# A change to a kernel

A Trainium2 kernel in Tile for eight cores. Each change is traced through the code before it is run; then its result is given, and at the end why.

## The inputs

From the reference program:

~~~python
kernel_name = 'mk_recurrent_d1_jaxref_r4_dee1c3'
_drawn_inputs = setup_float32
def setup_float32(seed: int=0):
    np.random.seed(seed)
    _w = jnp.asarray
    def _L0_attn_setup():
        import jax, jax.numpy as jnp
        import numpy as np
        B, S, H = (4, 512, 512)
        key = jax.random.key(0)
        k1, k2, k3 = jax.random.split(key, 3)
        xav_qkv = float(np.sqrt(6.0 / (H + 3 * H)))
        xav_out = float(np.sqrt(6.0 / (H + H)))
        return {'hidden_states': jax.random.normal(k1, (B, S, H), dtype=jnp.float32), 'w_qkv': jax.random.uniform(k2, (3 * H, H), minval=-xav_qkv, maxval=xav_qkv, dtype=jnp.float32), 'b_qkv': jnp.zeros((3 * H,), dtype=jnp.float32), 'w_out': jax.random.uniform(k3, (H, H), minval=-xav_out, maxval=xav_out, dtype=jnp.float32), 'b_out': jnp.zeros((H,), dtype=jnp.float32)}
    _L0_attn_in = _L0_attn_setup()
    def _L0_ffn_setup():
        import jax, jax.numpy as jnp
        import numpy as np
        TOP_K = 2
        EPS = 1e-06
        key = jax.random.key(0)
        ks = jax.random.split(key, 5)
        B, S, D, E = (4, 512, 512, 8)
        sd = 1.0 / np.sqrt(D)
        return {'x': jax.random.normal(ks[0], (B, S, D), jnp.float32), 'router_w': jax.random.normal(ks[1], (D, E), jnp.float32) * sd, 'router_b': jnp.zeros((E,), jnp.float32), 'expert_w': jax.random.normal(ks[2], (E, D, D), jnp.float32) * sd, 'expert_b': jnp.zeros((E, D), jnp.float32), 'proj_w': jax.random.normal(ks[3], (D, D), jnp.float32) * sd, 'proj_b': jnp.zeros((D,), jnp.float32), 'norm_w': jnp.ones((D,), jnp.float32)}
    _L0_ffn_in = _L0_ffn_setup()
    _d = {'L0_attn_hidden_states': _L0_attn_in['hidden_states'], 'L0_attn_w_qkv': _L0_attn_in['w_qkv'], 'L0_attn_b_qkv': _L0_attn_in['b_qkv'], 'L0_attn_w_out': _L0_attn_in['w_out'], 'L0_attn_b_out': _L0_attn_in['b_out'], 'L0_ffn_router_w': _L0_ffn_in['router_w'], 'L0_ffn_router_b': _L0_ffn_in['router_b'], 'L0_ffn_expert_w': _L0_ffn_in['expert_w'], 'L0_ffn_expert_b': _L0_ffn_in['expert_b'], 'L0_ffn_proj_w': _L0_ffn_in['proj_w'], 'L0_ffn_proj_b': _L0_ffn_in['proj_b'], 'L0_ffn_norm_w': _L0_ffn_in['norm_w']}
    _x0 = _d['L0_attn_hidden_states']
    _d['L0_attn_hidden_states'] = jax.random.normal(jax.random.fold_in(jax.random.key(0), 1), (2, 1024, 512), dtype=_x0.dtype)
    del _x0
    return _d
def setup_float32(seed=0):
    import zlib
    import numpy as np
    out = dict(_drawn_inputs(seed))
    spreads = {'L0_attn_b_qkv': (0.0, 0.1),
     'L0_attn_b_out': (0.0, 0.1),
     'L0_ffn_router_b': (0.0, 0.446),
     'L0_ffn_expert_b': (0.0, 0.8),
     'L0_ffn_proj_b': (0.0, 0.387),
     'L0_ffn_norm_w': (1.0, 0.2)}
    factors = {}
    for name, (base, spread) in spreads.items():
        noise = np.random.default_rng([zlib.crc32(name.encode()), seed]).standard_normal(out[name].shape)
        drawn = base * np.exp(spread * noise) if base else spread * noise
        out[name] = jnp.asarray(drawn.astype(out[name].dtype))
    for name, factor in factors.items():
        out[name] = (out[name] * factor).astype(out[name].dtype)
    return out
def setup_inputs():
    return {k: jnp.asarray(v).astype(jnp.bfloat16) for k, v in setup_float32(0).items()}
~~~

## The kernel

This version passes the check below. Lines that stand in the diff are not repeated here, as marked.

~~~python
import concourse.bass as bass
from concourse import mybir
from concourse.libnrt import (
    PhysicalAddress,
    get_dma_mask_from_physical,
    logical_to_physical_core_id,
)
from concourse.kernels.custom_comms.operand import DstId, remote_transfer
BF = mybir.dt.bfloat16
F32 = mybir.dt.float32
U32 = mybir.dt.uint32
U16 = mybir.dt.uint16
I32 = mybir.dt.int32
ENG = mybir.EngineType
WHY = "counts and prefix sums over the 512 (token, choice) slots of this core"
ACT = mybir.ActivationFunctionType
ALU = mybir.AluOpType
AX = mybir.AxisListType
GROUPS = [list(range(8))]
SC = 1.0 / (512.0 ** 0.5)
def input_shard_spec():
    return {"L0_attn_hidden_states": ("core_a", None, None)}
def send_to_rank0(tc, cc, sem, src, dst_of):
    for arm in tc.SwitchCoreId([mybir.EngineType.Pool], n=128):
        first = arm.logical - arm.logical % 8
        rank = arm.logical % 8
        phys = [logical_to_physical_core_id(first + r, 0, trn_type="TRN2") for r in range(8)]
        masks = [get_dma_mask_from_physical(p, phys[0]) for p in phys]
        pa = PhysicalAddress.from_phys(phys[0])
        if rank == 0:
            cc.wait_entry_barrier(synchronizes=[])
            cc.wait_inc(sem, sum(bin(m).count("1") for m in masks[1:]), acquire=[dst_of(r) for r in range(1, 8)])
        else:
            cc.remote_dma_fused([
                remote_transfer(
                    dst_ids=[DstId(rid=pa.rid, pnc=pa.pnc)],
                    dma_engine_mask=masks[rank],
                    remote_sem=sem.sem,
                    src=src,
                    dst=dst_of(rank),
                )
            ])
def kernel(tc, ins, outs):
    nc = tc.nc
    x = ins["L0_attn_hidden_states"][:, :, :]
    wqkv = ins["L0_attn_w_qkv"][:, :]
    bqkv = ins["L0_attn_b_qkv"][:]
    wo = ins["L0_attn_w_out"][:, :]
    bo = ins["L0_attn_b_out"][:]
    rw = ins["L0_ffn_router_w"][:, :]
    rb = ins["L0_ffn_router_b"][:]
    ew = ins["L0_ffn_expert_w"][:, :, :]
    eb = ins["L0_ffn_expert_b"][:, :]
    pw = ins["L0_ffn_proj_w"][:, :]
    pb = ins["L0_ffn_proj_b"][:]
    nw = ins["L0_ffn_norm_w"][:]
    out = outs[0][:, :, :]
# ... lines 58 to 66 stand in the diff
            uid[0] += 1
# ... lines 68 to 75 stand in the diff
        rbt = ct([128, 8], BF, "rbt")
        xt = [ct([128, 2, 512], BF, f"xt{s}") for s in range(4)]
        xr = x.flatten_outer_dims().rearrange("(s p n) d -> s p n d", p=128, n=2)
        ewt = [ct([128, 4, 512], BF, f"ew{e}") for e in range(8)]
        wqT = ct([128, 4, 512], BF, "wqT")
        wvT = ct([128, 4, 512], BF, "wvT")
        woT = ct([128, 4, 512], BF, "woT")
        wkn = ct([128, 4, 512], BF, "wkn")
        pwt = ct([128, 4, 512], BF, "pwt")
        bor = ct([1, 512], BF, "bor")
        pbt = ct([128, 512], BF, "pbt")
        nwt = ct([128, 512], BF, "nwt")
        def lde(e):
            nc.sync.dma_start(out=ewt[e][:], in_=ew[e].rearrange("(c p) f -> p c f", p=128))
        with tc.manual_schedule():
            nc.scalar.dma_start(out=vrows[:], in_=bqkv.rearrange("(c p) -> c p", p=128))
            nc.scalar.dma_start(out=rwt[:], in_=rw.rearrange("(c p) e -> p c e", p=128))
# ... lines 93 to 105 stand in the diff
            nc.gpsimd.memset(onesq[:], 1.0)
            upper = ct([128, 128], BF, "upper")
            nc.gpsimd.affine_select(
                out=upper[:], in_=onesq[:, 0:128], compare_op=ALU.is_gt, fill=0.0, base=0,
                pattern=[[1, 128]], channel_multiplier=-1)
            def iota(shape, name, pattern, cm):
                t = ct(shape, F32, name)
# ... lines 113 to 120 stand in the diff
            plo = ct([128, 2], F32, "plo")
            ploi = ct([128, 2], I32, "ploi")
# ... lines 123 to 146 stand in the diff
            for t, v in ((pbt, pb), (nwt, nw)):
                nc.sync.dma_start(out=t[:], in_=v.unsqueeze(0).broadcast_to([128, 512]))
            nc.sync.dma_start(out=bor[:], in_=bo.unsqueeze(0))
            nc.sync.dma_start_transpose(out=wvT[:], in_=wqkv[1024:1536, :])
# ... lines 151 to 160 stand in the diff
                nc.vector.bn_stats(st[:], xt[0][:, n, :])
                mv = ct([128, 2], F32, "mv")
                nc.vector.bn_aggr(mv[:], st[:])
                ve = ct([128, 1], F32, "ve")
                nc.vector.tensor_scalar(ve[:], mv[:, 1:2], 1e-5, None, op0=ALU.add)
                rstd = ct([128, 1], F32, "rstd")
                nc.gpsimd.tensor_tensor(rstd[:], ve[:], nhalf[:, 0:1], op=ALU.pow)
                mvs.append(mv)
# ... lines 169 to 178 stand in the diff
                for n in range(2):
                    st = ct([128, 6], F32, "st")
                    nc.vector.bn_stats(st[:], xt[s][:, n, :])
                    sts.append(st)
                for n in range(2):
                    nc.vector.bn_aggr(mv[:, n, :], sts[n][:])
                ve = ct([128, 2], F32, "ve")
# ... lines 186 to 216 stand in the diff
            mi = ct([128, 2, 8], U32, "mi")
            for n in range(2):
# ... lines 219 to 316 stand in the diff
                sme = ct([128, 1], F32, "sme")
                nc.scalar.activation(pe[:], p[:].rearrange("p a b -> p (a b)"), ACT.Exp, bias=nm[:], scale=SC, accum_out=sme[:])
                return pe, sme
            def normal(pe, sme):
                rs = ct([128, 1], F32, "rs")
                nc.vector.reciprocal(rs[:], sme[:])
                pn = ct([128, 1024], BF, "pn")
                nc.vector.tensor_scalar(pn[:], pe[:], rs[:], None, op0=ALU.mult)
# ... lines 325 to 465 stand in the diff
            t = ct([128, b - a], F32, "t")
            nc.vector.tensor_tensor(t[:], p[:], gs[n][:, a:b], op=ALU.mult)
            fin = ct([128, b - a], BF, "fin")
            nc.vector.tensor_tensor(fin[:], t[:], xt[0][:, n, a:b], op=ALU.add)
            return fin
        def store(i):
            n, a, b = pieces[i]
            with tc.If(pid == 0):
                dst = out.flatten_outer_dims().rearrange("(r p n) d -> p r n d", p=128, n=2)
                nc.sync.dma_start(out=dst[:, 0, n, a:b], in_=fins[i][:])
                nc.sync.dma_start(out=dst[:, 1:8, n, a:b], in_=every[i][:])
        tc.hold_ready_signals(GROUPS, behind=hold[0].ins)
        with tc.collective(replica_groups=GROUPS, shared_outs=[t[:] for t in every], sems=len(pieces)) as cc:
            def send(i, fin):
                send_to_rank0(tc, cc, cc.sems[i], fin[:], lambda r: every[i][:, r - 1, :])
            with tc.manual_schedule():
                f0 = outproj(*pieces[0])
            send(0, f0)
            with tc.manual_schedule():
                f1 = outproj(*pieces[1])
                f2 = outproj(*pieces[2])
            send(1, f1)
            send(2, f2)
            fins = [f0, f1, f2]
            for i in range(3):
                store(i)
~~~

## The check

Each version is built for the chip and then run in the instruction-level simulator with its race detector on. The run must end, and the outputs must be finite and agree with the reference within bounds. A version can fail by a data race, a semaphore race, a deadlock, NaN or inf, wrong values, a read of memory that it has not written, or a refusal by the build. The simulator fills memory that was never written with NaN and refuses most reads of bytes that still belong to an earlier tile. Tile gives a tile its slot at its first write; tiles of one tag take their slots in the order in which the code first writes them, while other ready work may be reordered; a deadlock over slots is found when the kernel is built.

## Change 1, to the kernel above

~~~diff
--- before.py
+++ after.py
@@ -58,9 +58,8 @@
     with (
         tc.tile_pool(name="const", bufs=1) as cp,
         tc.tile_pool(name="work", bufs=2) as wk,
-        tc.tile_pool(name="ps", bufs=2, space=bass.MemoryType.PSUM) as ps,
+        tc.tile_pool(name="ps", bufs=4, space=bass.MemoryType.PSUM) as ps,
         tc.tile_pool(name="ps2", bufs=2, space=bass.MemoryType.PSUM) as ps2,
-        tc.tile_pool(name="ps3", bufs=1, space=bass.MemoryType.PSUM) as ps3,
     ):
         uid = [0]
         def ct(shape, dt, name):
@@ -68,8 +67,8 @@
             return cp.tile(shape, dt, name=f"{name}_{uid[0]}")
         def bank(shape, dt=F32):
             return ps.tile(shape, dt, name="b", tag="b")
-        def small(shape, dt=BF):
-            return ps2.tile(shape, dt, name="s", tag="s")
+        def wide(shape=(128, 4, 256), dt=F32):
+            return ps2.tile(list(shape), dt, name="s", tag="s")
         vrows = ct([12, 128], BF, "vrows")
         ebr = ct([128, 512], BF, "ebr")
         rwt = ct([128, 4, 8], BF, "rwt")
@@ -93,13 +92,11 @@
             nc.scalar.dma_start(out=rbt[:], in_=rb.unsqueeze(0).broadcast_to([128, 8]))
             zeros = ct([128, 512], BF, "zeros")
             nc.vector.memset(zeros[:], 0.0)
-            eps = [ps3.tile([128, 2, 256], F32, name=f"eps{i}") for i in range(2)]
             ident = ct([128, 128], BF, "ident")
             nc.gpsimd.memset(ident[:], 0.0)
             nc.gpsimd.affine_select(
                 out=ident[:], in_=ident[:], compare_op=ALU.not_equal, fill=1.0, base=0,
                 pattern=[[-1, 128]], channel_multiplier=1)
-            nc.gpsimd.memset(ebr[:], 0.0)
             nhalf = ct([128, 2], F32, "nhalf")
             nc.gpsimd.memset(nhalf[:], -0.5)
             onesq = ct([128, 256], BF, "onesq")
@@ -113,8 +110,9 @@
                 nc.gpsimd.iota(t[:], pattern=pattern, base=0, channel_multiplier=cm, allow_small_or_imprecise_dtypes=True)
                 return t
             iota8 = iota([128, 8], "iota8", [[1, 8]], 0)
+            win8 = iota([128, 8], "win8", [[256, 8]], 0)
             iota32 = iota([128, 32], "iota32", [[16, 32]], 0)
-            tok = iota([128, 4], "tok", [[0, 2], [128, 2]], 1)
+            tok = iota([128, 4], "tok", [[128, 2], [0, 2]], 1)
             prt = ct([128, 1], I32, "prt")
             nc.gpsimd.iota(prt[:], pattern=[[0, 1]], base=0, channel_multiplier=1)
             qmod = iota([128, 8, 16], "qmod", [[0, 8], [1, 16]], 0)
@@ -123,24 +121,28 @@
             nc.vector.tensor_scalar(ploi[:, 0:1], prt[:], 15, None, op0=ALU.bitwise_and)
             nc.vector.tensor_scalar(ploi[:, 1:2], prt[:], 112, None, op0=ALU.bitwise_and)
             nc.vector.tensor_copy(plo[:], ploi[:])
+            win8b = ct([1, 8], BF, "win8b")
+            nc.vector.tensor_copy(win8b[:], win8[0:1, :])
             sel = ct([128, 128], BF, "sel")
             nc.vector.tensor_scalar(sel[:], qmod[:].rearrange("p a b -> p (a b)"), plo[:, 0:1], None, op0=ALU.is_equal)
             qmodb = ct([128, 128], BF, "qmodb")
             nc.vector.tensor_copy(qmodb[:], qmod[:].rearrange("p a b -> p (a b)"))
             mask8 = ct([128, 8], F32, "mask8")
             nc.vector.tensor_scalar(mask8[:], iota32[:, 0:8], plo[:, 1:2], None, op0=ALU.is_equal)
-            xg = ct([128, 2, 768, 2], BF, "xg")
-            nc.gpsimd.memset(xg[:, :, 512:768, :], 0.0)
+            xg = ct([128, 768, 4], BF, "xg")
+            idx = ct([128, 2, 34], U16, "idx")
+            nc.vector.memset(idx[:], 0)
             warm = ct([128, 2], F32, "warm")
-            nc.scalar.activation(warm[:], nhalf[:], ACT.Exp)
         for arm in tc.SwitchCoreId([ENG.SP], n=128):
             nc.sync.dma_start(out=xt[0][:], in_=xr[arm.logical % 4])
         with tc.manual_schedule():
+            nc.scalar.activation(warm[:], nhalf[:], ACT.Exp)
             nc.scalar.dma_start_transpose(out=wqT[:], in_=wqkv[0:512, :])
             pid = nc.sync.partition_id()
             for i in range(1, 4):
                 nc.sync.dma_start(out=xt[i][:], in_=xr[bass.ds((pid + i) % 4, 1), :, :, :].rearrange("s p n d -> (s p) n d"))
             nc.sync.dma_start(out=wkn[:], in_=wqkv[512:1024, :].rearrange("(c p) h -> p c h", p=128))
+            nc.gpsimd.memset(ebr[:], 0.0)
             nc.sync.dma_start(out=ebr[0:8, :], in_=eb)
             for e in range(8):
                 lde(e)
@@ -151,10 +153,11 @@
             nc.sync.dma_start(out=pwt[:], in_=pw.rearrange("(c p) f -> p c f", p=128))
             nc.sync.dma_start_transpose(out=woT[:], in_=wo[:, :])
             xn = [ct([128, 2, 512], BF, f"xn{s}") for s in range(4)]
-            xnT = [ct([128, 4, 256], BF, f"xnT{s}") for s in range(4)]
-            x0T = xnT[0]
+            xnT = [None] + [ct([128, 4, 256], BF, f"xnT{s}") for s in range(1, 4)]
+            x0q = ct([128, 256, 4], BF, "x0q")
+            dump = bank([128, 512])
             for i in range(10):
-                nc.tensor.matmul(eps[i % 2][:].rearrange("p a b -> p (a b)"), lhsT=zeros[:, 0:128], rhs=zeros[:], start=True, stop=True)
+                nc.tensor.matmul(dump[:], lhsT=zeros[:, 0:128], rhs=zeros[:], start=True, stop=True)
             mvs, rss = [], []
             for n in range(2):
                 st = ct([128, 6], F32, "st")
@@ -169,10 +172,15 @@
                 rss.append(rstd)
             for n in range(2):
                 nc.vector.tensor_scalar(xn[0][:, n, :], xt[0][:, n, :], mvs[n][:, 0:1], rss[n][:], op0=ALU.subtract, op1=ALU.mult)
-                pt = small([128, 4, 128])
+                pt = bank([128, 4, 128], BF)
                 for c in range(4):
                     nc.tensor.transpose(pt[:, c, :], xn[0][:, n, c * 128:(c + 1) * 128], ident[:])
-                (nc.scalar.copy, nc.vector.tensor_copy)[n](x0T[:, :, n * 128:(n + 1) * 128], pt[:])
+                (nc.scalar.copy, nc.vector.tensor_copy)[n](x0q[:, n * 128:(n + 1) * 128, :].rearrange("p t c -> p c t"), pt[:])
+            nc.gpsimd.memset(xg[:, 512:768, :], 0.0)
+            def x0T(c, t=slice(0, 256)):
+                return x0q[:, t, c]
+            def xT(s, c):
+                return xnT[s][:, c, :] if s else x0q[:, :, c]
             def ln_stats(s):
                 mv = ct([128, 2, 2], F32, "mv")
                 sts = []
@@ -186,31 +194,43 @@
                 nc.vector.tensor_scalar(ve[:], mv[:, :, 1], 1e-5, None, op0=ALU.add)
                 rstd = ct([128, 2], F32, "rstd")
                 nc.gpsimd.tensor_tensor(rstd[:], ve[:], nhalf[:], op=ALU.pow)
-                return mv, rstd
-            def ln_norm(s, mv, rstd):
+                return mv[:, :, 0], rstd
+            def ln_stats_act(s):
+                sm = ct([128, 2, 2], F32, "sm")
                 for n in range(2):
-                    nc.vector.tensor_scalar(xn[s][:, n, :], xt[s][:, n, :], mv[:, n, 0:1], rstd[:, n:n + 1], op0=ALU.subtract, op1=ALU.mult)
-            def ln_norm_act(s, mv, rstd):
-                nb = ct([128, 2], F32, "nb")
-                nc.vector.scalar_tensor_tensor(nb[:], mv[:, :, 0], -1.0, rstd[:], op0=ALU.mult, op1=ALU.mult)
+                    for i, f in enumerate((ACT.Identity, ACT.Square)):
+                        junk = wk.tile([128, 512], BF, name="junk")
+                        nc.scalar.activation(junk[:], xt[s][:, n, :], f, accum_out=sm[:, i, n:n + 1])
+                mean = ct([128, 2], F32, "mean")
+                nc.gpsimd.tensor_scalar(mean[:], sm[:, 0, :], 1.0 / 512, None, op0=ALU.mult)
+                m2 = ct([128, 2], F32, "m2")
+                nc.gpsimd.tensor_tensor(m2[:], mean[:], mean[:], op=ALU.mult)
+                ve = ct([128, 2], F32, "ve")
+                nc.gpsimd.tensor_scalar(ve[:], sm[:, 1, :], 1.0 / 512, 1e-5, op0=ALU.mult, op1=ALU.add)
+                vd = ct([128, 2], F32, "vd")
+                nc.gpsimd.tensor_tensor(vd[:], ve[:], m2[:], op=ALU.subtract)
+                vc = ct([128, 2], F32, "vc")
+                nc.gpsimd.tensor_scalar(vc[:], vd[:], 1e-5, None, op0=ALU.max)
+                rstd = ct([128, 2], F32, "rstd")
+                nc.gpsimd.tensor_tensor(rstd[:], vc[:], nhalf[:], op=ALU.pow)
+                return mean[:], rstd
+            def ln_norm(s, mean, rstd):
                 for n in range(2):
-                    nc.scalar.activation(xn[s][:, n, :], xt[s][:, n, :], ACT.Identity, bias=nb[:, n:n + 1], scale=rstd[:, n:n + 1])
-            def ln_transpose(s):
-                pt = small([128, 4, 256])
+                    nc.vector.tensor_scalar(xn[s][:, n, :], xt[s][:, n, :], mean[:, n:n + 1], rstd[:, n:n + 1], op0=ALU.subtract, op1=ALU.mult)
+            def ln_transpose(s, copy):
+                pt = bank([128, 4, 256], BF)
                 for n in range(2):
                     for c in range(4):
                         nc.tensor.transpose(pt[:, c, n * 128:(n + 1) * 128], xn[s][:, n, c * 128:(c + 1) * 128], ident[:])
-                nc.scalar.copy(xnT[s][:], pt[:])
+                copy(xnT[s][:], pt[:])
             plg = bank([128, 2, 8])
             for n in range(2):
                 for c in range(4):
-                    nc.tensor.matmul(plg[:, n, :], lhsT=x0T[:, c, n * 128:(n + 1) * 128], rhs=rwt[:, c, :], start=c == 0, stop=c == 3)
+                    nc.tensor.matmul(plg[:, n, :], lhsT=x0T(c, slice(n * 128, (n + 1) * 128)), rhs=rwt[:, c, :], start=c == 0, stop=c == 3)
             pv = bank([128, 12], BF)
             nc.tensor.transpose(pv[:], vrows[:], ident[:12, :12])
             vcol = ct([128, 12], F32, "vcol")
             nc.vector.tensor_copy(vcol[:], pv[:])
-            xpair = ct([128, 2, 256, 2], BF, "xpair")
-            nc.gpsimd.tensor_copy(xpair[:].rearrange("p h t j -> p h j t"), x0T[:].rearrange("p (h j) t -> p h j t", j=2))
             lg = ct([128, 2, 8], F32, "lg")
             nc.vector.tensor_tensor(lg[:], plg[:], rbt[:].unsqueeze(1).broadcast_to([128, 2, 8]), op=ALU.add)
             m8 = ct([128, 2, 8], F32, "m8")
@@ -219,98 +239,95 @@
                 nc.vector.max(m8[:, n, :], lg[:, n, :])
             for n in range(2):
                 nc.vector.max_index(mi[:, n, :], m8[:, n, :], lg[:, n, :])
-            dd = ct([128, 2], F32, "dd")
-            nc.vector.tensor_tensor(dd[:], m8[:, :, 0], m8[:, :, 1], op=ALU.subtract)
             mif = ct([128, 2, 2], F32, "mif")
-            nc.vector.tensor_copy(mif[:].rearrange("p k n -> p n k"), mi[:, :, 0:2])
-            eg = mif[:].rearrange("p k n -> p (k n)").unsqueeze(2).broadcast_to([128, 4, 8])
+            nc.vector.tensor_copy(mif[:], mi[:, :, 0:2])
+            eg = mif[:].rearrange("p n k -> p (n k)").unsqueeze(2).broadcast_to([128, 4, 8])
             i8 = iota8[:].unsqueeze(1).broadcast_to([128, 4, 8])
             oh = ct([128, 2, 4, 8], BF, "oh")
             nc.vector.tensor_tensor(oh[:, 0], i8, eg, op=ALU.is_equal)
             nc.vector.tensor_tensor(oh[:, 1], i8, eg, op=ALU.is_gt)
-            mv1, rstd1 = ln_stats(1)
-            nb1 = None
+            dd = ct([128, 2], F32, "dd")
+            nc.vector.tensor_tensor(dd[:], m8[:, :, 0], m8[:, :, 1], op=ALU.subtract)
+            a1 = ln_stats_act(1)
             qT = ct([128, 4, 256], BF, "qT")
             for o in range(4):
                 p = bank([128, 256])
                 for c in range(4):
-                    nc.tensor.matmul(p[:], lhsT=wqT[:, c, o * 128:(o + 1) * 128], rhs=x0T[:, c, :], start=c == 0, stop=c == 3)
+                    nc.tensor.matmul(p[:], lhsT=wqT[:, c, o * 128:(o + 1) * 128], rhs=x0T(c), start=c == 0, stop=c == 3)
                 nc.scalar.activation(qT[:, o, :], p[:], ACT.Identity, bias=vcol[:, o:o + 1])
             th = ct([128, 2], F32, "th")
             nc.scalar.activation(th[:], dd[:], ACT.Tanh, scale=0.5)
-            psl = small([128, 4, 8], F32)
+            psl = bank([128, 2, 4, 8])
             ones128 = onesq[:, 0:128]
-            nc.tensor.matmul(psl[:], lhsT=upper[:], rhs=oh[:, 0], start=True, stop=False, skip_group_check=True)
+            oh0 = oh[:, 0:1]
+            nc.tensor.matmul(psl[:], lhsT=upper[:], rhs=oh0.broadcast_to([128, 2, 4, 8]), start=True, stop=False, skip_group_check=True)
             for g in range(3):
-                nc.tensor.matmul(psl[:, g + 1:4, :], lhsT=ones128, rhs=oh[:, 0, g:g + 1, :].broadcast_to([128, 3 - g, 8]), start=False, stop=False, skip_group_check=True)
+                for i in range(2):
+                    nc.tensor.matmul(psl[:, i, g + 1:4, :], lhsT=ones128, rhs=oh[:, 0, g:g + 1, :].broadcast_to([128, 3 - g, 8]), start=False, stop=False, skip_group_check=True)
             for g in range(4):
-                nc.tensor.matmul(psl[:], lhsT=ones128, rhs=oh[:, 1, g:g + 1, :].broadcast_to([128, 4, 8]), start=False, stop=g == 3, skip_group_check=True)
-            pme = small([1, 2, 8], F32)
+                nc.tensor.matmul(psl[:, 0], lhsT=ones128, rhs=oh[:, 1, g:g + 1, :].broadcast_to([128, 4, 8]), start=False, stop=g == 3, skip_group_check=True)
+            nc.tensor.matmul(psl[:, 1], lhsT=onesq[0:1, 0:128], rhs=win8b[0:1, :].unsqueeze(1).broadcast_to([1, 4, 8]), start=False, stop=True, skip_group_check=True)
+            pme = bank([1, 2, 8])
             for g in range(4):
                 nc.tensor.matmul(pme[:], lhsT=onesq[:, 0:1], rhs=oh[:, :, g, :], start=g == 0, stop=g == 3)
-            ln_norm_act(1, mv1, rstd1)
-            stmp = ct([128, 4, 8], F32, "stmp")
-            nc.vector.tensor_tensor(stmp[:], psl[:], oh[:, 0], op=ALU.mult)
-            slot = ct([128, 4], F32, "slot")
+            a2 = ln_stats(2)
+            ln_norm(1, *a1)
+            stmp = ct([128, 2, 4, 8], F32, "stmp")
+            nc.vector.tensor_tensor(stmp[:], psl[:], oh0.broadcast_to([128, 2, 4, 8]), op=ALU.mult)
+            slot = ct([128, 2, 4], F32, "slot")
             nc.vector.reduce_sum(slot[:], stmp[:], axis=AX.X)
-            sloti = ct([128, 4], I32, "sloti")
+            sloti = ct([128, 2, 4], I32, "sloti")
             nc.vector.tensor_copy(sloti[:], slot[:])
-            lohi = ct([128, 2, 4], I32, "lohi")
+            lohi = ct([128, 2, 2, 4], I32, "lohi")
             nc.vector.tensor_scalar(lohi[:, 0], sloti[:], 15, None, op0=ALU.bitwise_and)
-            nc.vector.tensor_scalar(lohi[:, 1], sloti[:], 496, None, op0=ALU.bitwise_and)
-            lohf = ct([128, 2, 4], F32, "lohf")
+            nc.vector.tensor_scalar(lohi[:, 1], sloti[:], 2032, None, op0=ALU.bitwise_and)
+            lohf = ct([128, 2, 2, 4], F32, "lohf")
             nc.vector.tensor_copy(lohf[:], lohi[:])
-            lo, hi = lohf[:, 0, :], lohf[:, 1, :]
             ohlo = ct([128, 4, 128], BF, "ohlo")
             for g in range(4):
-                nc.vector.tensor_scalar(ohlo[:, g, :], qmodb[:], lohf[:, 0, g:g + 1], None, op0=ALU.is_equal)
+                nc.vector.tensor_scalar(ohlo[:, g, :], qmodb[:], lohf[:, 0, 0, g:g + 1], None, op0=ALU.is_equal)
             ohhi = ct([128, 4, 32], BF, "ohhi")
-            nc.vector.tensor_tensor(ohhi[:], iota32[:].unsqueeze(1).broadcast_to([128, 4, 32]), hi.unsqueeze(2).broadcast_to([128, 4, 32]), op=ALU.is_equal)
+            nc.vector.tensor_tensor(ohhi[:], iota32[:].unsqueeze(1).broadcast_to([128, 4, 32]), lohf[:, 1, 0, :].unsqueeze(2).broadcast_to([128, 4, 32]), op=ALU.is_equal)
             tokhi = ct([128, 4, 32], BF, "tokhi")
             nc.vector.tensor_tensor(tokhi[:], ohhi[:], tok[:].unsqueeze(2).broadcast_to([128, 4, 32]), op=ALU.mult)
             back = ct([128, 2, 4, 8], BF, "back")
             m84 = mask8[:].unsqueeze(1).broadcast_to([128, 4, 8])
-            nc.vector.tensor_tensor(back[:, 0], m84, hi.unsqueeze(2).broadcast_to([128, 4, 8]), op=ALU.mult)
-            nc.vector.tensor_tensor(back[:, 1], m84, lo.unsqueeze(2).broadcast_to([128, 4, 8]), op=ALU.mult)
-            meta = ct([1, 2, 8], I32, "meta")
-            nc.vector.tensor_scalar(meta[:, 0, :], pme[:, 0, :], 1.0, None, op0=ALU.max)
-            nc.vector.tensor_copy(meta[:, 1, :], pme[:, 1, :])
-            pix = small([128, 2, 32], F32)
+            for i in range(2):
+                nc.vector.tensor_tensor(back[:, i], m84, lohf[:, i, 1, :].unsqueeze(2).broadcast_to([128, 4, 8]), op=ALU.mult)
+            pix = bank([128, 2, 32])
             for g in range(4):
                 nc.tensor.matmul(pix[:, 0, :], lhsT=ohlo[:, g, :], rhs=tokhi[:, g, :], start=g == 0, stop=g == 3, skip_group_check=True)
             for i in range(2):
                 nc.tensor.matmul(pix[:, 1, :], lhsT=sel[:], rhs=back[:, i].rearrange("p a b -> p (a b)"), start=i == 0, stop=i == 1, skip_group_check=True)
-            idx = ct([128, 2, 32], U16, "idx")
-            nc.vector.tensor_scalar(idx[:], pix[:], 2.0, None, op0=ALU.mult)
-            for h in range(2):
-                nc.gpsimd.indirect_copy(xg[:, h, 0:512, :], xpair[:, h, :, :], idx[:, 0, :], i_know_this_is_slow=True)
+            nc.vector.tensor_scalar(idx[:, :, 0:32], pix[:], 4.0, None, op0=ALU.mult)
+            nc.gpsimd.indirect_copy(xg[:, 0:512, :], x0q[:], idx[:, 0, 0:32], i_know_this_is_slow=True)
+            meta = ct([1, 2, 8], I32, "meta")
+            nc.vector.tensor_scalar(meta[:, 0, :], pme[:, 0, :], 1.0, None, op0=ALU.max)
+            nc.vector.tensor_copy(meta[:, 1, :], pme[:, 1, :])
             w = ct([128, 2, 2], F32, "w")
-            nc.vector.tensor_scalar(w[:, 0, :], th[:], 0.5, 0.5, op0=ALU.mult, op1=ALU.add)
-            nc.vector.tensor_scalar(w[:, 1, :], th[:], -0.5, 0.5, op0=ALU.mult, op1=ALU.add)
-            mv2, rstd2 = ln_stats(2)
-            ln_transpose(1)
+            nc.vector.tensor_scalar(w[:, :, 0], th[:], 0.5, 0.5, op0=ALU.mult, op1=ALU.add)
+            nc.vector.tensor_scalar(w[:, :, 1], th[:], -0.5, 0.5, op0=ALU.mult, op1=ALU.add)
+            ln_transpose(1, nc.scalar.copy)
             qpT = ct([128, 4, 256], BF, "qpT")
             for o in range(4):
                 p = bank([128, 256])
                 for c in range(4):
                     nc.tensor.matmul(p[:], lhsT=wkn[:, c, o * 128:(o + 1) * 128], rhs=qT[:, c, :], start=c == 0, stop=c == 3)
                 nc.scalar.copy(qpT[:, o, :], p[:])
-            mv3, rstd3 = ln_stats(3)
-            ln_norm(2, mv2, rstd2)
-            ln_transpose(2)
-            ln_norm(3, mv3, rstd3)
-            ln_transpose(3)
-            def score(n):
-                p = small([128, 4, 256], F32)
-                for s in range(4):
-                    for c in range(4):
-                        nc.tensor.matmul(p[:, s, :], lhsT=qpT[:, c, n * 128:(n + 1) * 128], rhs=xnT[s][:, c, :], start=c == 0, stop=c == 3)
-                return p
-            def rowmax(p):
-                mx = ct([128, 1], F32, "mx")
-                nc.vector.reduce_max(mx[:], p[:].rearrange("p a b -> p (a b)"), axis=AX.X)
+            ln_norm(2, *a2)
+            a3 = ln_stats(3)
+            ln_transpose(2, nc.scalar.copy)
+            ln_norm(3, *a3)
+            def score(p, n, s):
+                for c in range(4):
+                    nc.tensor.matmul(p[:, s, :], lhsT=qpT[:, c, n * 128:(n + 1) * 128], rhs=xT(s, c), start=c == 0, stop=c == 3)
+            def half_max(mx, p, h):
+                nc.vector.reduce_max(mx[:, h:h + 1], p[:, 2 * h:2 * h + 2, :].rearrange("p a b -> p (a b)"), axis=AX.X)
+            def negmax(mx):
+                m = ct([128, 1], F32, "m")
+                nc.vector.tensor_tensor(m[:], mx[:, 0:1], mx[:, 1:2], op=ALU.max)
                 nm = ct([128, 1], F32, "nm")
-                nc.vector.tensor_scalar(nm[:], mx[:], -SC, None, op0=ALU.mult)
+                nc.vector.tensor_scalar(nm[:], m[:], -SC, None, op0=ALU.mult)
                 return nm
             def expo(p, nm):
                 pe = ct([128, 1024], BF, "pe")
@@ -325,141 +342,165 @@
                 return pn
             pT = [ct([128, 8, 128], BF, f"pT{n}") for n in range(2)]
             def ptrans(n, pn):
-                pt = small([128, 8, 128])
+                pt = bank([128, 8, 128], BF)
                 for j in range(8):
                     nc.tensor.transpose(pt[:, j, :], pn[:, j * 128:(j + 1) * 128], ident[:])
                 nc.vector.tensor_copy(pT[n][:], pt[:])
-            xe = [ct([128, 2, 256, 2], BF, f"xe{e}") for e in range(8)]
-            sl = ct([128, 2, 768, 2], BF, "sl")
-            slb = ct([128, 2, 512, 2], BF, "slb")
-            srs = [nc.tensor.shape_register(i) for i in range(24)]
+            xe = [ct([128, 256, 4], BF, f"xe{e}") for e in range(8)]
+            sl = ct([128, 8, 256, 4], BF, "sl")
+            slb = [ct([128, 258, 4], BF, f"slb{n}") for n in range(2)]
+            pes = [nc.tensor.shape_register(i) for i in range(24)]
+            acs = [nc.scalar.shape_register(i) for i in range(16)]
+            U = (1, 1)
             def load_counts():
                 _, cnt = nc.values_load_multi_w_load_instructions(
                     meta[0:1, 0, :], engines=[ENG.PE], min_val=1, max_val=256, skip_runtime_bounds_check_because=WHY)
                 for e in range(8):
                     nc.tensor.move_shape(
-                        [srs[2 * e], srs[2 * e + 1], srs[16 + e]],
-                        [[(2, cnt[e]), (1, 1), (1, 1), (1, 1)], [(1, cnt[e]), (1, 1), (1, 1), (1, 1)], [(0, cnt[e]), (1, 1), (1, 1), (1, 1)]])
-            def load_offsets(engine):
+                        [pes[3 * e], pes[3 * e + 1], pes[3 * e + 2]],
+                        [[(4, cnt[e]), U, U, U], [(1, cnt[e]), U, U, U], [(0, cnt[e]), U, U, U]])
+            def load_counts_act():
+                _, cnt = nc.values_load_multi_w_load_instructions(
+                    meta[0:1, 0, :], engines=[ENG.Activation], min_val=1, max_val=256, skip_runtime_bounds_check_because=WHY)
+                for e in range(8):
+                    nc.scalar.move_shape(
+                        [acs[2 * e], acs[2 * e + 1]],
+                        [[(1, cnt[e]), (256, 4), U, U], [(4, cnt[e]), (1, 4), U, U]])
+            def load_offsets():
                 _, off = nc.values_load_multi_w_load_instructions(
-                    meta[0:1, 1, :], engines=[engine], min_val=0, max_val=512, skip_runtime_bounds_check_because=WHY)
+                    meta[0:1, 1, :], engines=[ENG.DVE], min_val=0, max_val=512, skip_runtime_bounds_check_because=WHY)
                 return off
             def spread(e, off):
-                nc.vector.tensor_copy(xe[e][:], xg[:, :, bass.ds(off[e], 256), :])
-            def expert(e, h, off):
-                p = eps[e % 2]
-                for j in range(2):
-                    f = 2 * h + j
-                    o = p[:, j, :].shape_from_register(srs[2 * e + 1])
-                    nc.tensor.matmul(o, lhsT=ebr[:, f * 128:(f + 1) * 128], rhs=ident[:, e:e + 1].broadcast_to([128, 256]).shape_from_register(srs[16 + e]), start=True, stop=False, skip_group_check=True)
+                nc.vector.tensor_copy(xe[e][:], xg[:, bass.ds(off[e], 256), :])
+            def expert(e):
+                p = wide()
+                for f in range(4):
+                    o = p[:, f, :].shape_from_register(pes[3 * e + 1])
+                    nc.tensor.matmul(o, lhsT=ebr[:, f * 128:(f + 1) * 128], rhs=ident[:, e:e + 1].broadcast_to([128, 256]).shape_from_register(pes[3 * e + 2]), start=True, stop=False, skip_group_check=True)
                     for c in range(4):
-                        nc.tensor.matmul(o, lhsT=ewt[e][:, c, f * 128:(f + 1) * 128], rhs=xe[e][:, c // 2, :, c % 2].shape_from_register(srs[2 * e]), start=False, stop=c == 3, skip_group_check=True)
-                nc.scalar.activation(sl[:, h, bass.ds(off[e], 256), :].rearrange("p t j -> p j t"), p[:], ACT.Silu)
-            def gather_back(h):
-                return nc.gpsimd.indirect_copy(slb[:, h, :, :], sl[:, h, 0:512, :], idx[:, 1, :], i_know_this_is_slow=True)
-            def proj(n, k):
-                p = eps[k][:].rearrange("p a b -> p (a b)") if n else bank([128, 512])[:]
-                t = slice((2 * k + n) * 128, (2 * k + n + 1) * 128)
-                for c in range(4):
-                    nc.tensor.matmul(p, lhsT=slb[:, c // 2, t, c % 2], rhs=pwt[:, c, :], start=c == 0, stop=c == 3)
-                return p
-            def yadd(n, pa, pb_):
-                u = ct([128, 512], F32, "u")
-                nc.vector.scalar_tensor_tensor(u[:], pa, w[:, 0, n:n + 1], xbs[n][:], op0=ALU.mult, op1=ALU.add)
+                        nc.tensor.matmul(o, lhsT=ewt[e][:, c, f * 128:(f + 1) * 128], rhs=xe[e][:, :, c].shape_from_register(pes[3 * e]), start=False, stop=c == 3, skip_group_check=True)
+                nc.scalar.activation(
+                    sl[:, e].rearrange("p t f -> p f t").shape_from_register(acs[2 * e + 1]),
+                    p[:].shape_from_register(acs[2 * e]), ACT.Silu)
+            def gather_back(n):
+                return nc.gpsimd.indirect_copy(
+                    slb[n][:], sl[:].rearrange("p e t f -> p (e t) f"),
+                    idx[:, 1, n * 16:n * 16 + 17], i_know_this_is_slow=True)
+            wbs = ct([128, 2, 2, 128], BF, "wbs")
+            def weights_rows():
+                wd = ct([128, 2, 2, 128], BF, "wd")
+                for n in range(2):
+                    for k in range(2):
+                        nc.gpsimd.tensor_scalar(wd[:, n, k, :], ident[:], w[:, n, k:k + 1], None, op0=ALU.mult)
+                return wd
+            def weights_rows2(wd):
+                p = bank([128, 512])
+                nc.tensor.matmul(p[:], lhsT=ones128, rhs=wd[:].rearrange("p n k t -> p (n k t)"), start=True, stop=True)
+                nc.vector.tensor_copy(wbs[:].rearrange("p n k t -> p (n k t)"), p[:])
+            cb = ct([128, 2, 128, 4], BF, "cb")
+            def combine(n):
+                tm = wk.tile([128, 2, 128, 4], BF, name="tm")
+                nc.vector.tensor_tensor(tm[:], slb[n][:, 0:256, :].rearrange("p (k t) f -> p k t f", k=2), wbs[:, n].unsqueeze(3).broadcast_to([128, 2, 128, 4]), op=ALU.mult)
+                nc.vector.tensor_tensor(cb[:, n], tm[:, 0], tm[:, 1], op=ALU.add)
+            xbs, ys, rrs, gs = {}, {}, {}, {}
+            def xbias(n):
+                xb = ct([128, 512], BF, "xb")
+                nc.gpsimd.tensor_tensor(xb[:], xn[0][:, n, :], pbt[:], op=ALU.add)
+                xbs[n] = xb
+            def proj(n):
+                p = bank([128, 512])
+                for c in range(4):
+                    nc.tensor.matmul(p[:], lhsT=cb[:, n, :, c], rhs=pwt[:, c, :], start=c == 0, stop=c == 3)
                 y = ct([128, 512], F32, "y")
-                nc.vector.scalar_tensor_tensor(y[:], pb_, w[:, 1, n:n + 1], u[:], op0=ALU.mult, op1=ALU.add)
-                return y
-            rrs, gs = {}, {}
-            def gate_square(n, y):
+                nc.vector.tensor_tensor(y[:], p[:], xbs[n][:], op=ALU.add)
+                ys[n] = y
+            def gate_square(n):
                 ss = ct([128, 1], F32, "ss")
                 junk = wk.tile([128, 512], BF, name="junk")
-                nc.scalar.activation(junk[:], y[:], ACT.Square, accum_out=ss[:])
+                nc.scalar.activation(junk[:], ys[n][:], ACT.Square, accum_out=ss[:])
                 ms = ct([128, 1], F32, "ms")
                 nc.gpsimd.tensor_scalar(ms[:], ss[:], 1.0 / 512, 1e-6, op0=ALU.mult, op1=ALU.add)
                 rr = ct([128, 1], F32, "rr")
                 nc.gpsimd.tensor_tensor(rr[:], ms[:], nhalf[:, 0:1], op=ALU.pow)
                 rrs[n] = rr
-            def gate_g(n, y):
+            def gate_g(n):
                 z = ct([128, 512], F32, "z")
-                nc.vector.scalar_tensor_tensor(z[:], y[:], rrs[n][:], nwt[:], op0=ALU.mult, op1=ALU.mult)
+                nc.vector.scalar_tensor_tensor(z[:], ys[n][:], rrs[n][:], nwt[:], op0=ALU.mult, op1=ALU.mult)
                 g = ct([128, 512], F32, "g")
                 nc.scalar.activation(g[:], z[:], ACT.Silu)
                 gs[n] = g
             cT = ct([128, 4, 256], BF, "cT")
             vT = ct([128, 4, 256], BF, "vT")
             def ctx(n, copy):
-                t = slice(n * 128, (n + 1) * 128)
-                for c in range(4):
-                    p = small([128, 128], F32)
+                p = bank([128, 4, 128])
+                for c in range(4):
                     for j in range(8):
-                        nc.tensor.matmul(p[:], lhsT=xn[j // 2][:, j % 2, c * 128:(c + 1) * 128], rhs=pT[n][:, j, :], start=j == 0, stop=j == 7)
-                    copy(cT[:, c, t], p[:])
+                        nc.tensor.matmul(p[:, c, :], lhsT=xn[j // 2][:, j % 2, c * 128:(c + 1) * 128], rhs=pT[n][:, j, :], start=j == 0, stop=j == 7)
+                copy(cT[:, :, n * 128:(n + 1) * 128], p[:])
             def values(n):
-                t = slice(n * 128, (n + 1) * 128)
+                p = bank([128, 4, 128])
                 for o in range(4):
-                    p = small([128, 128], F32)
                     for c in range(4):
-                        nc.tensor.matmul(p[:], lhsT=wvT[:, c, o * 128:(o + 1) * 128], rhs=cT[:, c, t], start=c == 0, stop=c == 3)
-                    nc.vector.tensor_scalar(vT[:, o, t], p[:], vcol[:, 8 + o:9 + o], None, op0=ALU.add)
+                        nc.tensor.matmul(p[:, o, :], lhsT=wvT[:, c, o * 128:(o + 1) * 128], rhs=cT[:, c, n * 128:(n + 1) * 128], start=c == 0, stop=c == 3)
+                nc.vector.tensor_tensor(vT[:, :, n * 128:(n + 1) * 128], p[:], vcol[:, 8:12].unsqueeze(2).broadcast_to([128, 4, 128]), op=ALU.add)
+            s0, s1 = wide(), wide()
+            mx0, mx1 = ct([128, 2], F32, "mx"), ct([128, 2], F32, "mx")
+            score(s0, 0, 0)
+            score(s0, 0, 1)
+            half_max(mx0, s0, 0)
+            ln_transpose(3, nc.scalar.copy)
+            score(s0, 0, 2)
+            score(s0, 0, 3)
+            half_max(mx0, s0, 1)
+            nm0 = negmax(mx0)
+            pe0, l0 = expo(s0, nm0)
+            for s in range(4):
+                score(s1, 1, s)
+                if s % 2:
+                    half_max(mx1, s1, s // 2)
+            nm1 = negmax(mx1)
+            pe1, l1 = expo(s1, nm1)
+            nc.scalar.activation(warm[:], nhalf[:], ACT.Silu)
+            load_counts_act()
             load_counts()
-            s0 = score(0)
-            s1 = score(1)
-            m0 = rowmax(s0)
-            pe0, l0 = expo(s0, m0)
-            m1 = rowmax(s1)
-            pe1, l1 = expo(s1, m1)
-            nc.scalar.activation(warm[:], nhalf[:], ACT.Silu)
-            offv = load_offsets(ENG.DVE)
-            offa = load_offsets(ENG.Activation)
-            spread(0, offv)
-            spread(1, offv)
-            expert(0, 0, offa)
-            expert(1, 0, offa)
+            wd = weights_rows()
+            xbias(0)
+            xbias(1)
             pn0 = normal(pe0, l0)
-            spread(2, offv)
-            spread(3, offv)
+            off = load_offsets()
+            spread(0, off)
+            spread(1, off)
+            ptrans(0, pn0)
+            expert(0)
             pn1 = normal(pe1, l1)
-            expert(2, 0, offa)
-            expert(3, 0, offa)
+            ctx(0, nc.vector.tensor_copy)
+            expert(1)
+            weights_rows2(wd)
+            spread(2, off)
+            expert(2)
+            spread(3, off)
+            ptrans(1, pn1)
+            expert(3)
             for e in range(4, 8):
-                spread(e, offv)
-            ptrans(0, pn0)
-            ptrans(1, pn1)
-            expert(4, 0, offa)
-            expert(5, 0, offa)
-            expert(6, 0, offa)
-            expert(7, 0, offa)
+                spread(e, off)
+                expert(e)
             gather_back(0)
-            xbs = []
-            for n in range(2):
-                xb = ct([128, 512], BF, "xb")
-                nc.vector.tensor_tensor(xb[:], xn[0][:, n, :], pbt[:], op=ALU.add)
-                xbs.append(xb)
-            expert(0, 1, offa)
-            expert(1, 1, offa)
-            ctx(0, nc.vector.tensor_copy)
-            expert(2, 1, offa)
-            expert(3, 1, offa)
+            hold = [gather_back(1)]
+            ctx(1, nc.scalar.copy)
             values(0)
-            expert(4, 1, offa)
-            expert(5, 1, offa)
-            ctx(1, nc.vector.tensor_copy)
-            expert(6, 1, offa)
-            expert(7, 1, offa)
-            hold = [gather_back(1)]
+            combine(0)
+            proj(0)
+            gate_square(0)
             values(1)
-            ys = {}
-            for n in range(2):
-                pa = proj(n, 0)
-                pb_ = proj(n, 1)
-                ys[n] = yadd(n, pa, pb_)
-                gate_square(n, ys[n])
-            for n in range(2):
-                gate_g(n, ys[n])
+            combine(1)
+            proj(1)
+            gate_g(0)
+            gate_square(1)
+            gate_g(1)
         pieces = [(0, 0, 512), (1, 0, 256), (1, 256, 512)]
         every = [ct([128, 7, b - a], BF, f"ev{i}") for i, (n, a, b) in enumerate(pieces)]
         def outproj(n, a, b):
-            p = small([128, b - a], F32)
+            p = bank([128, b - a])
             nc.tensor.matmul(p[:], lhsT=onesq[0:1, 0:128], rhs=bor[:, a:b], start=True, stop=False)
             for c in range(4):
                 nc.tensor.matmul(p[:], lhsT=vT[:, c, n * 128:(n + 1) * 128], rhs=woT[:, c, a:b], start=False, stop=c == 3)
~~~

### Trace

1. The hunks, in diff order.
 - Pools: `ps` goes from 2 to 4 bufs, `ps3` (`eps`) goes, `small` becomes `wide` ([128,4,256] F32, tag "s").
 - Constants: `win8`, `win8b`, reordered `tok`, `xg` as [128,768,4], `idx` as [128,2,34] with a memset; `ebr` memset and Exp warm-up moved.
 - LN: `x0q` replaces `xnT[0]` and `xpair`; `ln_stats_act` is new.
 - Routing: `psl`, `slot`, `lohi` gain a second index set.
 - Experts: all four f in one pass, ACT shape registers, `sl` as [128,8,256,4], two `slb`.
 - Combination before projection (`wbs`, `cb`); new main order; `outproj` uses `bank`.

2. PSUM space. The largest `bank` tiles are [128,4,256] BF, [128,8,128] BF, [128,4,128] F32 and [128,512] F32, each 2048 B, one bank. Four bufs take 4 banks. `wide` is 4096 B, 2 banks, times 2 bufs. The total is 8 of 8. No matmul crosses a bank: `p[:, f, :]` is 1024 B at offsets 0, 1024, 2048, 3072.

3. SBUF. Roughly, in KiB: weights and `xt` 60, `xn`/`xnT`/`x0q` 16, `xg` 6, `xe` 16, `sl` 16, `slb` 4, softmax tiles 12, `y,z,g` 12, `every` 14, `tm`/`junk` 6, the rest near 30. That is about 192, against the roughly 208 usable that the Trainium skill's SBUF page gives. The additions (`sl` +10, `tm` 4, `wbs`/`wd`/`cb` 4) are partly repaid by `u` and `xpair`. It fits.

4. Is the windowed index right? `upper` with start covers both `psl[:, 0]` and `psl[:, 1]`; the three `ones128` steps run for i=0,1 on `psl[:, i, g+1:4, :]`. Only `psl[:, 0]` gets the lesser-expert counts; `psl[:, 1]` gets `win8b` = 256·e, up to 1792, exact in BF. One start marks the bank, and later matmuls add. After `oh0` and the sum, slot 1 holds 256e + rank, at most 2047. Mask 2032 keeps bits 4 to 10; 2032 = 127·16 is exact in BF. For the compact set, below 512, 2032 and 496 agree. `lohf[:, i, 1, :]` for i=0,1 gives lo then hi, summed into `pix[:, 1, :]`. Multiplied by 4, the maximum is 8188, inside u16 and inside `sl`'s 8192 elements.

5. Group order. `mif` is now (n,k), so g = 2n+k; `tok` has pattern [[128,2],[0,2]], hence 0,0,128,128 plus the partition. Token p of group g lands at partition p%16, column 8g + p//16. `gather_back(n)` starts at column 16n, so its first 256 entries are k=0 then k=1 over 128 tokens. `combine` views `slb[n][:, 0:256, :]` as (k t), and `w[:, :, 0]`, `w[:, :, 1]` are indexed (n,k). They agree.

6. Why 258 entries with 17 columns? 17·16 = 272 ≥ 258. For n=1 the columns are 16..32; column 32 holds the memset 0, since `idx[:, :, 0:32]` is all that gets rewritten. Index 0 is expert 0, slot 0, and `op0=ALU.max` with 1.0 makes every count at least 1, so that element is written. For n=0 column 16 holds valid indices of n=1. Entries 256 and 257 are never read by `combine`.

7. Does the gather touch unwritten `sl`? ACT writes only cnt[e] slots of each 256 block. Every real index is 256e + rank with rank < cnt[e]; each token takes distinct experts, so cnt ≤ 256. The source AP covers the unwritten slots but no index selects them. `sl` has its own const slot, so no earlier tile owns those bytes. Whether the simulator inspects the whole source operand is not shown; this stays a residual risk.

8. Shape registers on ACT. Input: (1,cnt),(256,4) against p [128,4,256]. Output: (4,cnt),(1,4) against `p t f -> p f t`, strides 4 and 1. Both walk t inside f and agree. ACT reads only columns the matmuls wrote, since `pes[3 * e + 1]` limits output to the same cnt; stale PSUM in `wide` is never read. The read spans two adjacent banks, and the Trainium skill's advanced details permit several banks in one instruction. The register form for ACT is not printed elsewhere.

9. Expert inputs. `xe[e][:, :, c]` has step 4 with (4,cnt). `spread` copies `xg[off:off+256]`, at most row 767; rows 512..767 come from the moved memset and 0..511 from the gather. The gather reads `x0q`, whose element 4t+c is channel chunk c of token t, with indices 4t. Both halves n=0 and n=1 of `x0q` are written before it.

10. Slots and cycles. Tag "b" runs psl, pme, pix, ln1, qp0 …; qp0 needs psl freed by `stmp`, which needs `ln_norm(1, *a1)` on DVE, which needs ACT sums and GpSimd ops issued earlier. qp1 can take the slot of pix, freed by `idx` ahead of the two `meta` ops that free pme; `idx` needs only pix, earlier on PE. Tag "s": s0, s1, expert 0 waits for `expo(s0)`, expert 1 for `expo(s1)`, expert 7 for expert 5's Silu; ACT has these in that order. PE `ptrans(0)` waits for `pn0`, ahead of the spreads on DVE. GpSimd issues a1, a2's pow, the gather, a3's pow; no edge points back.

11. Score order: `score(s0, 0, 2)` and s=3 follow `ln_transpose(3, …)`, whose `xn[3]` comes from `ln_norm(3, *a3)`. `half_max(mx0, s0, 0)` reads bank 0 of s0 while later scores write bank 1. Groups inside one bank (`ctx`, `values`, `expert`) run to stop before the next start; a start clears bits, not data.

12. Arithmetic of the rest. `ln_stats_act` gives sumsq/512 + 1e-5 − mean², clamped at 1e-5, to the power −0.5. `wbs` is ones times diag(w), so w[t] lands on every partition. Combining before `pwt` is linear, and the bias in `xbias` is added once, unweighted. GpSimd operands (`sm`, `ident`, `w`, `xn`, `pbt`) are all SBUF. DVE broadcasts fold to at most three free dims.

13. Forecast: no fault is established. The riskiest access is the gather from partly written `sl`, closed by rank < cnt and by the zeroed column 32; the residue is builder limits on the wider `indirect_copy` and ACT shape registers. A pass is expected.

Verdict before the run: it passes the check (chance of passing: 73 in 100).

### Result

The version read memory that it had not written, or went out of bounds.

~~~text
concourse.bass_interp.WorkerFailure: Worker process crashed during simulation: 1 (exit code 1), 2 (exit code 1), 3 (exit code 1), 4 (exit code 1), 5 (exit code 1), 6 (exit code 1), 7 (exit code 1), 8 (exit code 1)
Worker 1 raised RuntimeError: Attempt to read data for sbuf tensor sl_109_598 (id: 118) accessed memory that's partially uninitialized
(The other workers' errors are in this exception's `raised`, and on stderr.)
~~~

## Trying a fix

Step 7 left this open as a residual risk. Worker 1 names `sl`: `gather_back` passes all 8·256 slots, while the ACT write through `acs[2 * e + 1]` fills only cnt[e] per expert. The whole source is checked, so the unselected slots need defined bytes before the Silus.

~~~diff
--- before.py
+++ after.py
@@ -349,4 +349,5 @@
             xe = [ct([128, 256, 4], BF, f"xe{e}") for e in range(8)]
             sl = ct([128, 8, 256, 4], BF, "sl")
+            nc.gpsimd.memset(sl[:], 0.0)
             slb = [ct([128, 258, 4], BF, f"slb{n}") for n in range(2)]
             pes = [nc.tensor.shape_register(i) for i in range(24)]
~~~

All 8192 elements per partition of `sl` become defined, and each Silu overwrites its counted slots after the memset, an order that Tile supplies. No space is added. On GpSimd the memset stands behind the first gather and the last LN power and waits for neither expert nor gather of results, so no cycle arises. The rest of the chain, from `combine` through the wider gather's values to the sends, has not been proved by the failed run. Chance of passing: 80 in 100.

The patched version was refused by the build.

~~~text
(IndirectCopy: I-521)Source Kernel "test_kernel:timed_kernel"File "kernel.py",line 303 [INTERNAL_ERROR] [NCC_IXCG864] ISA check failed - Please open a support ticket at https:/issues/new. You may also be able to obtain more information using the 'XLA_IR_DEBUG' and 'XLA_HLO_DEBUG' environment variables.
~~~

### A second try, on top of the first

The first fault appears cured: `sl` is no longer named, and another refusal shows, on `IndirectCopy` I-521. Line 303, counted through the hunk headers, is the gather of `xg[:, 0:512, :]` from `x0q`. The message does not name the failed term. Against the passing form, the indices stay 512 and the index slice stays 32 columns, but each index moves 4 elements instead of 2, and the output has 512·4 = 2048 elements instead of 1024. The likely fault is that width or that total. `gather_back` shares the slip: 258·4 = 1032. Two-wide halves of 512·2 = 1024 answer both readings, while splitting by index alone would keep the width. So `x0q`, `xg`, `xe`, `sl` and `slb` take a half dimension, and the factor on the indices goes from 4 to 2; windows, counts and early combination stay.

~~~diff
--- before.py
+++ after.py
@@ -130,5 +130,5 @@
             mask8 = ct([128, 8], F32, "mask8")
             nc.vector.tensor_scalar(mask8[:], iota32[:, 0:8], plo[:, 1:2], None, op0=ALU.is_equal)
-            xg = ct([128, 768, 4], BF, "xg")
+            xg = ct([128, 2, 768, 2], BF, "xg")
             idx = ct([128, 2, 34], U16, "idx")
             nc.vector.memset(idx[:], 0)
@@ -155,5 +155,5 @@
             xn = [ct([128, 2, 512], BF, f"xn{s}") for s in range(4)]
             xnT = [None] + [ct([128, 4, 256], BF, f"xnT{s}") for s in range(1, 4)]
-            x0q = ct([128, 256, 4], BF, "x0q")
+            x0q = ct([128, 2, 256, 2], BF, "x0q")
             dump = bank([128, 512])
             for i in range(10):
@@ -176,10 +176,10 @@
                 for c in range(4):
                     nc.tensor.transpose(pt[:, c, :], xn[0][:, n, c * 128:(c + 1) * 128], ident[:])
-                (nc.scalar.copy, nc.vector.tensor_copy)[n](x0q[:, n * 128:(n + 1) * 128, :].rearrange("p t c -> p c t"), pt[:])
-            nc.gpsimd.memset(xg[:, 512:768, :], 0.0)
+                (nc.scalar.copy, nc.vector.tensor_copy)[n](x0q[:, :, n * 128:(n + 1) * 128, :].rearrange("p h t j -> p h j t"), pt[:].rearrange("p (h j) t -> p h j t", j=2))
+            nc.gpsimd.memset(xg[:, :, 512:768, :], 0.0)
             def x0T(c, t=slice(0, 256)):
-                return x0q[:, t, c]
+                return x0q[:, c // 2, t, c % 2]
             def xT(s, c):
-                return xnT[s][:, c, :] if s else x0q[:, :, c]
+                return xnT[s][:, c, :] if s else x0q[:, c // 2, :, c % 2]
             def ln_stats(s):
                 mv = ct([128, 2, 2], F32, "mv")
@@ -300,6 +300,7 @@
             for i in range(2):
                 nc.tensor.matmul(pix[:, 1, :], lhsT=sel[:], rhs=back[:, i].rearrange("p a b -> p (a b)"), start=i == 0, stop=i == 1, skip_group_check=True)
-            nc.vector.tensor_scalar(idx[:, :, 0:32], pix[:], 4.0, None, op0=ALU.mult)
-            nc.gpsimd.indirect_copy(xg[:, 0:512, :], x0q[:], idx[:, 0, 0:32], i_know_this_is_slow=True)
+            nc.vector.tensor_scalar(idx[:, :, 0:32], pix[:], 2.0, None, op0=ALU.mult)
+            for h in range(2):
+                nc.gpsimd.indirect_copy(xg[:, h, 0:512, :], x0q[:, h, :, :], idx[:, 0, 0:32], i_know_this_is_slow=True)
             meta = ct([1, 2, 8], I32, "meta")
             nc.vector.tensor_scalar(meta[:, 0, :], pme[:, 0, :], 1.0, None, op0=ALU.max)
@@ -347,8 +348,8 @@
                     nc.tensor.transpose(pt[:, j, :], pn[:, j * 128:(j + 1) * 128], ident[:])
                 nc.vector.tensor_copy(pT[n][:], pt[:])
-            xe = [ct([128, 256, 4], BF, f"xe{e}") for e in range(8)]
-            sl = ct([128, 8, 256, 4], BF, "sl")
+            xe = [ct([128, 2, 256, 2], BF, f"xe{e}") for e in range(8)]
+            sl = ct([128, 2, 2048, 2], BF, "sl")
             nc.gpsimd.memset(sl[:], 0.0)
-            slb = [ct([128, 258, 4], BF, f"slb{n}") for n in range(2)]
+            slb = ct([128, 2, 512, 2], BF, "slb")
             pes = [nc.tensor.shape_register(i) for i in range(24)]
             acs = [nc.scalar.shape_register(i) for i in range(16)]
@@ -360,5 +361,5 @@
                     nc.tensor.move_shape(
                         [pes[3 * e], pes[3 * e + 1], pes[3 * e + 2]],
-                        [[(4, cnt[e]), U, U, U], [(1, cnt[e]), U, U, U], [(0, cnt[e]), U, U, U]])
+                        [[(2, cnt[e]), U, U, U], [(1, cnt[e]), U, U, U], [(0, cnt[e]), U, U, U]])
             def load_counts_act():
                 _, cnt = nc.values_load_multi_w_load_instructions(
@@ -367,5 +368,5 @@
                     nc.scalar.move_shape(
                         [acs[2 * e], acs[2 * e + 1]],
-                        [[(1, cnt[e]), (256, 4), U, U], [(4, cnt[e]), (1, 4), U, U]])
+                        [[(1, cnt[e]), (256, 2), U, U], [(2, cnt[e]), (1, 2), U, U]])
             def load_offsets():
                 _, off = nc.values_load_multi_w_load_instructions(
@@ -373,5 +374,5 @@
                 return off
             def spread(e, off):
-                nc.vector.tensor_copy(xe[e][:], xg[:, bass.ds(off[e], 256), :])
+                nc.vector.tensor_copy(xe[e][:], xg[:, :, bass.ds(off[e], 256), :])
             def expert(e):
                 p = wide()
@@ -380,12 +381,11 @@
                     nc.tensor.matmul(o, lhsT=ebr[:, f * 128:(f + 1) * 128], rhs=ident[:, e:e + 1].broadcast_to([128, 256]).shape_from_register(pes[3 * e + 2]), start=True, stop=False, skip_group_check=True)
                     for c in range(4):
-                        nc.tensor.matmul(o, lhsT=ewt[e][:, c, f * 128:(f + 1) * 128], rhs=xe[e][:, :, c].shape_from_register(pes[3 * e]), start=False, stop=c == 3, skip_group_check=True)
-                nc.scalar.activation(
-                    sl[:, e].rearrange("p t f -> p f t").shape_from_register(acs[2 * e + 1]),
-                    p[:].shape_from_register(acs[2 * e]), ACT.Silu)
-            def gather_back(n):
-                return nc.gpsimd.indirect_copy(
-                    slb[n][:], sl[:].rearrange("p e t f -> p (e t) f"),
-                    idx[:, 1, n * 16:n * 16 + 17], i_know_this_is_slow=True)
+                        nc.tensor.matmul(o, lhsT=ewt[e][:, c, f * 128:(f + 1) * 128], rhs=xe[e][:, c // 2, :, c % 2].shape_from_register(pes[3 * e]), start=False, stop=c == 3, skip_group_check=True)
+                for h in range(2):
+                    nc.scalar.activation(
+                        sl[:, h, e * 256:(e + 1) * 256, :].rearrange("p t j -> p j t").shape_from_register(acs[2 * e + 1]),
+                        p[:, 2 * h:2 * h + 2, :].shape_from_register(acs[2 * e]), ACT.Silu)
+            def gather_back(h):
+                return nc.gpsimd.indirect_copy(slb[:, h, :, :], sl[:, h, :, :], idx[:, 1, 0:32], i_know_this_is_slow=True)
             wbs = ct([128, 2, 2, 128], BF, "wbs")
             def weights_rows():
@@ -399,9 +399,10 @@
                 nc.tensor.matmul(p[:], lhsT=ones128, rhs=wd[:].rearrange("p n k t -> p (n k t)"), start=True, stop=True)
                 nc.vector.tensor_copy(wbs[:].rearrange("p n k t -> p (n k t)"), p[:])
-            cb = ct([128, 2, 128, 4], BF, "cb")
+            cb = ct([128, 2, 2, 128, 2], BF, "cb")
             def combine(n):
-                tm = wk.tile([128, 2, 128, 4], BF, name="tm")
-                nc.vector.tensor_tensor(tm[:], slb[n][:, 0:256, :].rearrange("p (k t) f -> p k t f", k=2), wbs[:, n].unsqueeze(3).broadcast_to([128, 2, 128, 4]), op=ALU.mult)
-                nc.vector.tensor_tensor(cb[:, n], tm[:, 0], tm[:, 1], op=ALU.add)
+                tm = wk.tile([128, 2, 256, 2], BF, name="tm")
+                for h in range(2):
+                    nc.vector.tensor_tensor(tm[:, h], slb[:, h, n * 256:(n + 1) * 256, :], wbs[:, n].rearrange("p k t -> p (k t)").unsqueeze(2).broadcast_to([128, 256, 2]), op=ALU.mult)
+                nc.vector.tensor_tensor(cb[:, n], tm[:, :, 0:128, :], tm[:, :, 128:256, :], op=ALU.add)
             xbs, ys, rrs, gs = {}, {}, {}, {}
             def xbias(n):
@@ -412,5 +413,5 @@
                 p = bank([128, 512])
                 for c in range(4):
-                    nc.tensor.matmul(p[:], lhsT=cb[:, n, :, c], rhs=pwt[:, c, :], start=c == 0, stop=c == 3)
+                    nc.tensor.matmul(p[:], lhsT=cb[:, n, c // 2, :, c % 2], rhs=pwt[:, c, :], start=c == 0, stop=c == 3)
                 y = ct([128, 512], F32, "y")
                 nc.vector.tensor_tensor(y[:], p[:], xbs[n][:], op=ALU.add)
~~~

The first gather returns to the output and source sizes of the version that passed. The second has its passing output size; its largest index is 2·2047 = 4094, inside 4096 source elements. That source is four times the earlier 1024, the main open point. Space stays about level, and `slb` shrinks slightly. Both halves of `sl` stay zeroed, and GpSimd order brings no cycle. A wrong view in the relayout would show as wrong values. Chance of passing: 73 in 100.

The patched version passed the check.

The last run confirms both faults gone, not which hunk ended the refusal; it was not run on a chip. "The first fault appears cured" came too early: that build refusal showed no simulated read. "shares the slip" is unproven. By the stated build-then-run order, the same wide gather had already been built. The memset only quiets the read check. The relayout gives up token-half gathers: `combine(0)` now waits for both.

## Why change 1 failed

The rule, from the first message read with the code: every byte of the source operand must have been written, indexed or not. Before the change, full 256-slot windows at `bass.ds(off[e], 256)`, which overlap or abut with counts at most 256, covered `sl[:, h, 0:512, :]`.

By the code, the unwritten slots of `sl` would do no harm on a chip in the failing version: used indices have rank < cnt[e], and padding index 0 points at a slot written because counts are at least 1. Not run on a chip.

For the build refusal the runs fix no rule. Gather width or total is a guess that the stated build-then-run order speaks against, and the last patch changed both together with the layout of `sl` and `slb`.

The trace in hindsight. Step 7 went wrong. It had the place and the facts, then left the checker's reach as "a residual risk", assuming in effect that the read is judged by the indices. Comparing 2048 slots named with about 512 written would have shown the loss of coverage.

Step 13 repeated the error by treating rank < cnt as the closing line; that line closes only wrong values. Step 6's argument about index 0 holds for values but likewise does not cover the operand check.

The recounted numbers of steps 2 and 4 stand: eight PSUM banks, top index 8188. Step 13 did name builder limits on the wider `indirect_copy`, but the runs do not show that such a limit exists. The refusal came after a patch that added only a memset, and the patched version changed too much at once to tell.

To carry over. When a change makes a producer write only a run-time count of each window, compare the bytes it writes with the whole source operand of the later indexed copy, since this simulator judged the operand and not the indexed elements.
